# A change to a kernel

A Trainium2 kernel in raw Bass. Each change is traced through the code before it is run; then its result is given, and at the end why.

## The inputs

From the reference program:

~~~python
kernel_name = 'mk_decoder_preln_d1_seqx_r4_b667c4'
~~~

The reference program's inputs, by name, type and shape:

~~~text
x: float32 [4, 512, 256]
ctx_1024: float32 [4, 1601, 256]
L0_attn_Wz_f: float32 [256, 256]
L0_attn_bz_f: float32 [256]
L0_attn_Wh_f: float32 [256, 256]
L0_attn_bh_f: float32 [256]
L0_attn_Wz_b: float32 [256, 256]
L0_attn_bz_b: float32 [256]
L0_attn_Wh_b: float32 [256, 256]
L0_attn_bh_b: float32 [256]
L0_attn_W_out: float32 [512, 256]
L0_attn_b_out: float32 [256]
L0_xattn_Wq: float32 [256, 256]
L0_xattn_Wk: float32 [256, 256]
L0_xattn_Wv: float32 [256, 256]
L0_ffn_Wq: float32 [256, 512]
L0_ffn_bq: float32 [512]
L0_ffn_bn_gamma: float32 [64]
L0_ffn_bn_beta: float32 [64]
L0_ffn_sub_key0: float32 [32, 32]
L0_ffn_sub_key1: float32 [32, 32]
L0_ffn_expert_down: float32 [256, 256]
L0_ffn_expert_up: float32 [256, 256]
~~~

## The kernel

This version passes the check below. Parts that the changes do not touch are left out, as marked.

~~~python
import itertools
import concourse.bass as bass
from concourse import mybir
from contextlib import ExitStack
F32 = mybir.dt.float32
F32R = mybir.dt.float32r
ALU = mybir.AluOpType
ACT = mybir.ActivationFunctionType
AX = mybir.AxisListType
P = 128
BATCH, SEQ, D = 4, 512, 256
TOKENS = BATCH * SEQ
TPB = SEQ // P
TILES = TOKENS // P
DC = D // P
# ... lines 16 to 23 left out
HEADS, QD = 8, 64
HALF = QD // 2
KEYS, TOPK, EXPERTS = 32, 4, 256
QC = HEADS * QD // P
# ... lines 28 to 30 left out
class Stage:
# ... lines 32 to 37 left out
    def sem(self, name):
        return self.sems.enter_context(self.nc.semaphore(f"{self.name}_{name}"))
# ... lines 40 to 54 left out
def split_products(pe, out, pairs):
    n = len(pairs)
    for i, ((lh, ll), (rh, rl)) in enumerate(pairs):
        pe.matmul(out, lh, rh, start=(i == 0), stop=False)
        pe.matmul(out, lh, rl, start=False, stop=False)
        last = pe.matmul(out, ll, rh, start=False, stop=(i == n - 1))
    return last
def rstd_tail(dve, link, ve, root, y, t, u, rstd):
    link(dve.reciprocal(y, root))
    link(dve.tensor_tensor(t, y, y, ALU.mult))
    link(dve.scalar_tensor_tensor(out=u, in0=t, scalar=-0.5, in1=ve, op0=ALU.mult, op1=ALU.mult))
    return dve.scalar_tensor_tensor(out=rstd, in0=u, scalar=1.5, in1=y, op0=ALU.add, op1=ALU.mult)
def stage_gru(nc, keep, d, ctx, sems):
# ... lines 68 to 70 left out
    st = Stage(nc, ctx, "gru", sems)
    LEFT = keep["moments_left"]
    ZB = 3
# ... lines 74 to 89 left out
    stats = st.sb("stats", [P, TILES, 6])
# ... lines 91 to 95 left out
    pP = keep["pQ"]
    pOs = [bank.rearrange("p (t d) -> p t d", d=D) for bank in (keep["pR"][:, DC], keep["pA"][:])]
    GATES = ("Wz_f", "Wh_f", "Wz_b", "Wh_b")
    ld_x0 = [st.sem(f"ld_x0{t}") for t in range(TPB)]
    ld_x = [st.sem(f"ld_x{b}") for b in range(BATCH)]
    ld_w = [st.sem(f"ld_{n}") for n in GATES]
    ld_wa, ld_wv, ld_bias, ld_bout, ld_wout = (
        st.sem(n) for n in ("ld_wa", "ld_wv", "ld_bias", "ld_bout", "ld_wout"))
    xn0_ready, x0T_mm, x0Th_ready, x0Tl_ready, mhalf_set = (
        st.sem(n) for n in ("xn0_ready", "x0T_mm", "x0Th_ready", "x0Tl_ready", "mhalf_set"))
    dve_chain, ident_set, ident_ready, table_set = (st.sem(n) for n in ("dve_chain", "ident_set", "ident_ready", "table_set"))
    ve_ready, root_ready, nbias_ready = st.sem("ve_ready"), st.sem("root_ready"), st.sem("nbias_ready")
    half_ready, offset1_ready, offset_ready = st.sem("half_ready"), st.sem("offset1_ready"), st.sem("offset_ready")
    wh_ready, wl_pool, wl_dve = st.sem("wh_ready"), st.sem("wl_pool"), st.sem("wl_dve")
    prep_mm, prep_hi, prep_lo = st.sem("prep_mm"), st.sem("prep_hi"), st.sem("prep_lo")
    xn_ready, xT_mm, xTh_ready, xTl_ready = (st.sem(n) for n in ("xn_ready", "xT_mm", "xTh_ready", "xTl_ready"))
    proj_mm, gates, g_ready, zg_ready, h_ready = (
        st.sem(n) for n in ("proj_mm", "gates", "g_ready", "zg_ready", "h_ready"))
    ve2_ready, q0_mm, q0_high, q0_low = (st.sem(n) for n in ("ve2_ready", "q0_mm", "q0_high", "q0_low"))
    xb_ready, out_mm, x2_ready = st.sem("xb_ready"), st.sem("out_mm"), st.sem("x2_ready")
    ld_piece = [st.sem(f"ld_piece{n}") for n in range(RAW)]
    piece_hi, piece_lo, pad_set = st.sem("piece_hi"), st.sem("piece_lo"), st.sem("pad_set")
# ... lines 118 to 151 left out
    def gpsimd(pool):
# ... lines 153 to 187 left out
        for b in range(BATCH):
            for u in range(UNITS):
# ... lines 190 to 208 left out
                for t in biased(b, u):
                    xb = x_all[:, b * TPB + t]
                    pool.tensor_tensor(xb, xb, bout[:], ALU.add).then_inc(xb_ready, 1)
        piece_lows(range(LATE, BATCH * UNITS))
    def scalar(act):
# ... lines 214 to 231 left out
        def normalise(b, tiles):
# ... lines 233 to 238 left out
            elif b > 2:
# ... lines 240 to 296 left out
    def vector(dve):
        chained = [0]
        def link(ins):
            chained[0] += 1
            ins.then_inc(dve_chain, 1)
            dve.wait_ge(dve_chain, chained[0])
        def moments(tiles, out, stat):
            for t in tiles:
                last = dve.bn_stats(stat[:, t], x_all[:, t])
            link(last)
            for t in tiles:
                last = dve.bn_aggr(out[:, t], stat[:, t])
            link(last)
# ... lines 310 to 320 left out
        def variances(b):
# ... lines 322 to 324 left out
            moments(range(b * TPB, (b + 1) * TPB), mv1, stats)
# ... lines 326 to 328 left out
            dve.tensor_scalar(ve[:, b * TPB:(b + 1) * TPB], mv1[:, b * TPB:(b + 1) * TPB, 1], LN_EPS, None,
                              ALU.add).then_inc(ve_ready, 1)
        for t in range(TPB):
            dve.wait_ge(ld_x0[t], 16)
            last = dve.bn_stats(stats[:, t], x_all[:, t])
        link(last)
        for t in range(TPB):
            last = dve.bn_aggr(mv1[:, t], stats[:, t])
        link(last)
        dve.tensor_scalar(ve[:, 0:TPB], mv1[:, 0:TPB, 1], LN_EPS, None, ALU.add).then_inc(ve_ready, 1)
# ... lines 339 to 349 left out
        dve.tensor_scalar(bias_half[:], bias[:], 0.5, None, ALU.add).then_inc(half_ready, 1)
        variances(1)
        weight_low(2)
        def candidate(n):
# ... lines 354 to 358 left out
            dve.scalar_tensor_tensor(out=g[:, u % 2], in0=hp, scalar=bias_half[:, 2 * way + 1, ch:ch + 1],
                                     in1=sg[:, u % 2], op0=ALU.add, op1=ALU.max).then_inc(g_ready, 1)
        dve.wait_ge(half_ready, 1)
        candidate(0)
        def scan(b, u):
# ... lines 364 to 368 left out
            keepg, add = c[:, n % ZB], z[:, n % ZB]
            if u >= DC:
                keepg, add = c[:, n % ZB, ::-1], z[:, n % ZB, ::-1]
            dve.tensor_tensor_scan(hT[:, b % 2, u], keepg, add, 0.0, ALU.mult, ALU.add).then_inc(h_ready, 1)
        def residual(b, half):
# ... lines 374 to 376 left out
            dve.tensor_tensor(xb, pOs[half], xb, ALU.add).then_inc(x2_ready, 1)
        def new_moments(b):
            dve.wait_ge(x2_ready, 2 * (b + 1))
            tiles = slice(b * TPB, (b + 1) * TPB)
            moments(range(b * TPB, (b + 1) * TPB), mv2, stats2)
            dve.tensor_scalar(nmean[:, tiles], mv2[:, tiles, 0], -1.0, None, ALU.mult)
            dve.tensor_scalar(ve[:, tiles], mv2[:, tiles, 1], LN_EPS, None, ALU.add).then_inc(ve2_ready, 1)
# ... lines 384 to 417 left out
    def tensor(pe):
# ... lines 419 to 432 left out
        def first_projection():
            cols, out = slice(0, P), pP[:, 0]
            pe.wait_ge(wh_ready, 1)
            for k in range(DC):
                pe.wait_ge(x0Th_ready, k + 1)
                pe.matmul(out, wh[:, 0, k, cols], xTh[:, 0, k], start=(k == 0), stop=False)
            pe.wait_ge(wl_dve, 1)
            for k in range(DC):
                pe.matmul(out, wl[:, 0, k, cols], xTh[:, 0, k], start=False, stop=False)
            for k in range(DC):
                pe.wait_ge(x0Tl_ready, k + 1)
                last = pe.matmul(out, wh[:, 0, k, cols], xTl[:, 0, k], start=False, stop=(k == DC - 1))
# ... lines 445 to 468 left out
        def first_queries():
            pe.wait_ge(xTl_ready, BATCH)
            for c in range(DC):
                split_products(pe, pT[:, c], [
# ... lines 473 to 481 left out
        for b in range(BATCH):
            if b >= 1:
                pe.wait_ge(xTl_ready, b)
            for j in range(2 * UNITS):
# ... lines 486 to 496 left out
                cols = slice(ch * P, (ch + 1) * P)
                if n in (1, 2 * DC, 2 * DC + 1):
                    pe.wait_ge(wh_ready, 2 * way + m + 1)
                    for i, part in enumerate(((wh, xTh), (wh, xTl), (wl, xTh))):
# ... lines 501 to 504 left out
                        for k in range(DC):
                            last = pe.matmul(pP[:, n % 4], part[0][:, 2 * way + m, k, cols], part[1][:, 0, k],
# ... lines 507 to 512 left out
                split_products(pe, pP[:, n % 4], [
                    ((wh[:, 2 * way + m, k, cols], wl[:, 2 * way + m, k, cols]),
# ... lines 515 to 522 left out
def stage_attention(nc, keep, d, ctx, sems):
# ... lines 524 to 577 left out
    st = Stage(nc, ctx, "att", sems)
    rstd3, mhalf = keep["rstd3"], keep["mhalf"]
    xT1, key, bq = keep["qT0"], keep["key"], keep["bq"]
# ... lines 581 to 588 left out
    stats = st.sb("stats", [P, TILES, 6])
# ... lines 590 to 595 left out
    pS, pA, pR = keep["pQ"], keep["pA"], keep["pR"]
    gru = keep["gru"]
    LASTB, UNITS = BATCH - 1, 2 * DC
    dve_chain, xn_ready = st.sem("dve_chain"), st.sem("xn_ready")
    root_ready, ve_ready, root3_ready, ve3_ready = (
        st.sem(n) for n in ("root_ready", "ve_ready", "root3_ready", "ve3_ready"))
    ld_piece = [st.sem(f"ld_piece{n}") for n in range(RAW)]
    piece_hi, piece_lo, pad_set = st.sem("piece_hi"), st.sem("piece_lo"), st.sem("pad_set")
    bank_full, bank_high, bank_free = st.sem("bank_full"), st.sem("bank_high"), st.sem("bank_free")
    score_mm, max_ready, exp_ready, rinv_ready = (st.sem(n) for n in ("score_mm", "max_ready", "exp_ready", "rinv_ready"))
    value_mm, value_high, value_low, x3_ready = (st.sem(n) for n in ("value_mm", "value_high", "value_low", "x3_ready"))
    zeroed, ld_key, ld_bq = st.sem("zeroed"), st.sem("ld_key"), st.sem("ld_bq")
    query_mm, query_read = st.sem("query_mm"), st.sem("query_read")
    keep["att"] = {"query_mm": query_mm, "query_read": query_read, "x3_ready": x3_ready, "root3_ready": root3_ready,
# ... lines 610 to 636 left out
        bank = pR[:, n % RING]
# ... lines 638 to 646 left out
    def wait_overwrite(eng, it):
# ... lines 648 to 650 left out
        elif kind == "X" and a >= 2:
            eng.wait_ge(bank_full, place[("Q", a - 1, DC - 1)] + 1)
        elif kind == "Q" and a >= 2:
            eng.wait_ge(score_mm, KB * TPB * (a - 1))
        elif kind == "P" and a >= 2:
            eng.wait_ge(value_mm, NG * (a // 2 * 2 - 1) + i + 1)
    def sync(sp):
# ... lines 658 to 662 left out
        sp.dma_start(bq[:], d["fbq"]).then_inc(ld_bq, 16)
# ... lines 664 to 698 left out
    def scalar(act):
# ... lines 700 to 715 left out
        def query(j):
# ... lines 717 to 719 left out
            if j < EVICTED:
                act.wait_ge(query_mm, j + 1)
                act.activation(keep["raw"][:, j], pS[:, j], ACT.Identity, bias=bq[:, j:j + 1]).then_inc(query_read, 1)
# ... lines 723 to 728 left out
        for g in range(TILES + 3):
# ... lines 730 to 732 left out
            for it in SLOTS[g]:
# ... lines 734 to 745 left out
                elif it[0] == "F":
                    query(it[2])
                elif it[0] == "V":
                    values_high(it[1] // 2)
                elif it[0] in "XQP":
# ... lines 751 to 754 left out
    def vector(dve):
# ... lines 756 to 760 left out
        def link(ins):
            dve.wait_ge(dve_chain, note(ins))
        def normalise(b):
# ... lines 764 to 769 left out
            for t in range(TPB):
                i = (b % BATCH) * TPB + t
                mv, by = (mv2, rstd) if b < BATCH else (mv3, rstd3)
                last = dve.tensor_scalar(xn[:, t], x_all[:, i], mv[:, i, 0:1], by[:, i:i + 1],
# ... lines 774 to 781 left out
        def output(g):
            n = place[("O", g, 0)]
            dve.wait_ge(bank_full, n + 1)
            dve.scalar_tensor_tensor(out=x_all[:, g], in0=pR[:, n % RING, 0:D], scalar=rinv[:, g % TPB:g % TPB + 1],
                                     in1=x_all[:, g], op0=ALU.mult, op1=ALU.add).then_inc(bank_free, 1)
# ... lines 787 to 792 left out
        def new_moments(g):
            dve.wait_ge(bank_free, place[("O", g, 0)] + 1)
            link(dve.bn_stats(stats[:, g], x_all[:, g]))
            dve.bn_aggr(mv3[:, g], stats[:, g]).then_inc(x3_ready, 1)
        def row_max(g):
# ... lines 798 to 809 left out
            link(dve.tensor_reduce(tmax[:, h:h + 1], mx[:, h], AX.X, ALU.max))
            dve.tensor_scalar(nmax[:, h:h + 1], tmax[:, h:h + 1], -ATT_SCALE, None, ALU.mult).then_inc(max_ready, 1)
        def left_moments(b):
            dve.wait_ge(gru["x2_ready"], 2 * (b + 1))
            left = range(b * TPB, (b + 1) * TPB)
            for t in left:
                last = dve.bn_stats(stats[:, t], x_all[:, t])
            link(last)
            for t in left:
                last = dve.bn_aggr(mv2[:, t], stats[:, t])
            link(last)
        def last_residual(half):
# ... lines 822 to 824 left out
            dve.tensor_tensor(x_all[:, a:a + 2], gru["pO"][half], x_all[:, a:a + 2], ALU.add)\
                .then_inc(gru["x2_ready"], 1)
        for g in range(TILES + 3):
            if 0 <= g - 1 < TILES:
                h = (g - 1) % 2
                dve.wait_ge(exp_ready, 2 * g)
                link(dve.tensor_tensor(rowsum[:, h:h + 1], part[:, h, 0:1], part[:, h, 1:2], ALU.add))
# ... lines 832 to 839 left out
            for it in SLOTS[g]:
# ... lines 841 to 844 left out
                elif it[0] == "S":
                    new_moments(it[1])
                elif it[0] == "V":
                    values_low(it[1] // 2)
                elif it[0] in "XQP":
                    low(it)
            if g == 2:
                left_moments(3)
                dve.tensor_scalar(ve[:, 2 * TPB:], mv2[:, 2 * TPB:, 1], LN_EPS, None, ALU.add).then_inc(ve_ready, 1)
# ... lines 854 to 857 left out
            if TPB < g < TILES and g % TPB == 3:
                a = g - 3 - TPB
                dve.wait_ge(x3_ready, a + TPB)
                dve.tensor_scalar(ve3[:, a:a + TPB], mv3[:, a:a + TPB, 1], LN_EPS, None, ALU.add)\
                    .then_inc(ve3_ready, 1)
    def tensor(pe):
# ... lines 864 to 881 left out
        def scores(g):
# ... lines 883 to 888 left out
            for j in range(KB):
# ... lines 890 to 898 left out
                split_products(pe, pS[:, j, 0:e - a], [
                    (tuple(q[:, k, t * P:(t + 1) * P] for q in qT[b % 2]),
                     (cTh[b % 2][:, k, a:e], cTl[b % 2][:, k, a:e])) for k in range(DC)]).then_inc(score_mm, 1)
        def item(it):
# ... lines 903 to 922 left out
            if kind == "F":
# ... lines 924 to 927 left out
                cols = slice(i * P, (i + 1) * P)
                split_products(pe, pS[:, i], [
                    ((keep["wqh"][:, k, cols], keep["wql"][:, k, cols]), (xT[0][:, k], xT[1][:, k]))
                    for k in range(DC)]).then_inc(query_mm, 1)
# ... lines 932 to 942 left out
            elif kind == "Q":
                pe.wait_ge(bank_free, place[("X", a, DC - 1)] + 1)
                last = split_products(pe, bank, [
                    ((Mh[:, k, i * P:(i + 1) * P], Ml[:, k, i * P:(i + 1) * P]), (xT[0][:, k], xT[1][:, k]))
                    for k in range(DC)])
            elif kind == "P":
# ... lines 949 to 953 left out
            else:
                pe.wait_ge(value_low, a // 2 + 1)
                cols = slice(a % 2 * P, (a % 2 + 1) * P)
                last = split_products(pe, bank[:, 0:D], [
                    ((vT[0][:, k, cols], vT[1][:, k, cols]), (WvTh[:, k], WvTl[:, k])) for k in range(DC)])
# ... lines 959 to 969 left out
def stage_ffn(nc, keep, d, ctx, sems):
    x_all, ident, mv3, rstd3, mhalf = (keep[n] for n in ("x", "ident", "mv3", "rstd3", "mhalf"))
    raw, pQ, key, bq = (keep[n] for n in ("raw", "pQ", "key", "bq"))
# ... lines 973 to 987 left out
    QS = BATCH * QC
    ES = BATCH * DC
    st = Stage(nc, ctx, "ffn", sems)
    att = keep["att"]
    for n in ("wqh", "wql"):
        st.sb(n, [P, DC, QC * P], F32R)
    st.sb("down", [P, DC, D])
    down = keep["down"]
    dnh, dnl = (st.sb(n, [P, DC, D], F32R) for n in ("dnh", "dnl"))
# ... lines 997 to 1003 left out
    pair = st.sb("pair", [P, P])
# ... lines 1005 to 1008 left out
    qT = st.sb("qT", [P, QC, TOKENS - SEQ])
    gT = st.sb("gT", [P, DC, TOKENS])
    xTs = [keep["xT0"], keep["qT0"]] + [[st.sb(f"xT{b}{n}", [P, DC, SEQ], F32R) for n in "hl"] for b in range(2, BATCH)]
    stats = st.sb("stats", [P, QS, 6])
    mv, avg = st.sb("mv", [P, 2]), st.sb("avg", [P, 2])
    nmean, diff, bve, brstd = (st.sb(n, [P, 1]) for n in ("nmean", "diff", "bve", "brstd"))
    bn = st.sb("bn", [P, 2])
    sq = st.sb("sq", [P, 2, QC, COLS])
# ... lines 1017 to 1026 left out
    first = st.sb("first", [P, 2, PER, HEADS, FIRSTS])
    prod = st.sb("prod", [P, PB, HEADS, EXPERTS])
    hT = st.sb("hT", [P, 2, DC, P])
    pT = pW = st.ps("pT", [P, DC, SEQ])
    pO, pS = pQ[:, 0:2], pQ[:, 2:4]
    pK = pN = st.ps("pK", [P, SEQ])
    pB = st.ps("pB", [P, SEQ])
    ny = pB[:, 128:128 + MOST]
    total = pB[:, 256:256 + PER * HALVES].rearrange("p (h s) -> p h s", s=2)
    inv = pB[:, 320:320 + PER * HALVES].rearrange("p (h s) -> p h s", s=2)
    lead = pB[:, 384:384 + PER * HEADS * FIRSTS].rearrange("p (t h i) -> p t h i", t=PER, i=FIRSTS)
    def query(c, a, e):
        return raw[:, c, a:e] if a < SEQ else qT[:, c, a - SEQ:e - SEQ]
    def expert_bank(m):
        return (pT[:, 0], pT[:, 1], pO[:, 0], pO[:, 1])[m % 4]
    ld_small, ld_up = st.sem("ld_small"), st.sem("ld_up")
    pair_ready, const_ready, dve_chain = (st.sem(n) for n in ("pair_ready", "const_ready", "dve_chain"))
    ve3_ready, rstd3_ready, k2_ready, kinv_ready, bve_ready, brstd_ready = (
        st.sem(n) for n in ("ve3_ready", "rstd3_ready", "k2_ready", "kinv_ready", "bve_ready", "brstd_ready"))
    down_high, down_low = st.sem("down_high"), st.sem("down_low")
    keyn_ready, key_mm, key_ready = st.sem("keyn_ready"), st.sem("key_mm"), st.sem("key_ready")
    xn_ready, xT_mm, xTh_ready, xTl_ready = (st.sem(n) for n in ("xn_ready", "xT_mm", "xTh_ready", "xTl_ready"))
    query_mm, query_read, expert_mm, expert_read, gelu_ready = (
        st.sem(n) for n in ("query_mm", "query_read", "expert_mm", "expert_read", "gelu_ready"))
    mv_ready, avg_mm, bn_ready = st.sem("mv_ready"), st.sem("avg_mm"), st.sem("bn_ready")
    sq_ready, sq_pool, norm_mm, n2_ready, nroot_ready, ninv_ready = (
        st.sem(n) for n in ("sq_ready", "sq_pool", "norm_mm", "n2_ready", "nroot_ready", "ninv_ready"))
    q_ready_dve, q_ready_pool, q_ready_act = (st.sem(n) for n in ("q_ready_dve", "q_ready_pool", "q_ready_act"))
    score_mm, s_ready, raised, top_ready, e_ready, picked_ready, near_ready = (
        st.sem(n) for n in ("score_mm", "s_ready", "raised", "top_ready", "e_ready", "picked_ready", "near_ready"))
    weights_ready, rest_ready, prod_done, pool_chain, part_pool, part_act, part_dve, weight_mm, h_ready, out_mm = (
        st.sem(n) for n in ("weights_ready", "rest_ready", "prod_done", "pool_chain", "part_pool", "part_act", "part_dve", "weight_mm",
                            "h_ready", "out_mm"))
    y_ready, y_added, stored = st.sem("y_ready"), st.sem("y_added"), st.sem("stored")
    x_high, x_low = st.sem("x_high"), st.sem("x_low")
    def wait_output(eng, i):
        if i < ADDED:
            eng.wait_ge(y_ready, i + 1)
        else:
            eng.wait_ge(y_added, i - ADDED + 1)
# ... lines 1067 to 1073 stand in the diff
        if n == 0 and c < ACT_CHUNKS:
            eng.wait_ge(sq_ready, c + 1)
        elif n < 2:
            eng.wait_ge(sq_pool, QC * n + c + 1 - ACT_CHUNKS)
        else:
            eng.wait_ge(sq_ready, ACT_CHUNKS + QC * (n - 2) + c + 1)
    def wait_query(eng, n, chunks):
        if n < FIRST_POOL:
            eng.wait_ge(q_ready_dve, QC * n + chunks)
        elif n < FIRST_ACT:
            eng.wait_ge(q_ready_pool, QC * (n - FIRST_POOL) + chunks)
        else:
            eng.wait_ge(q_ready_act, QC * (n - FIRST_ACT) + chunks)
    def weights_at(i):
        if i == 0:
            return 1
        return i // PER + 2 if i < LASTS else LASTS // PER + 2 + i - LASTS
    def last_sum(c):
        return (pW[:, (TILES - 1) % 2], pN)[c][:, 0:P]
    def outer(eng, i, a, b, factor=None):
        n, t = i // PER, i % PER
# ... lines 1095 to 1100 left out
    def wait_attention(eng):
        eng.wait_ge(att["query_mm"], QC)
# ... lines 1103 to 1114 left out
    def gpsimd(pool):
# ... lines 1116 to 1123 left out
        pool.memset(pair[:], 0.0).then_inc(pair_ready, 1)
        pool.memset(group_of[:], 0.0).then_inc(const_ready, 1)
        for n, off in enumerate((0, QD, -QD)):
            pool.wait_ge(pair_ready, n + 1)
            pool.affine_select(out=pair[:], in_=pair[:], compare_op=ALU.not_equal, fill=0.5, base=off,
                               pattern=[[-1, P]], channel_multiplier=1).then_inc(pair_ready, 1)
        pool.wait_ge(const_ready, 3)
        pool.wait_ge(pair_ready, 4)
        for q in range(4):
            pool.memset(group_of[q * HALF:(q + 1) * HALF, q:q + 1], 1.0).then_inc(const_ready, 1)
        pool.wait_ge(const_ready, 7)
        pool.tensor_copy(identr[:], ident[:]).then_inc(x_low, 1)
        for b in range(HALVED // TPB):
            tiles = slice(b * TPB, (b + 1) * TPB)
            pool.tensor_copy(xh[:, tiles], x_all[:, tiles]).then_inc(x_high, 1)
            pool.wait_ge(x_high, b + 1)
            for i in range(b * TPB, (b + 1) * TPB):
                pool.tensor_tensor(xl[i], x_all[:, i], xh[:, i].bitcast(F32), ALU.subtract).then_inc(x_low, 1)
        pool.wait_ge(bve_ready, 1)
        pool.tensor_tensor(brstd[:], bve[:], mhalf[:], ALU.pow).then_inc(brstd_ready, 1)
        pool.wait_ge(bn_ready, 1)
        for c in range(ACT_CHUNKS, QC):
# ... lines 1146 to 1152 stand in the diff
            for c in range(QC):
                q = query(c, n * COLS, (n + 1) * COLS)
                pool.tensor_scalar(q, q, bn[:, 0:1], bn[:, 1:2], ALU.mult, ALU.add).then_inc(q_ready_pool, 1)
        def selected(i):
            pool.wait_ge(picked_ready, i + 1)
            pool.tensor_tensor(near[:, (i // PER) % 2, i % PER], e[:, (i // PER) % 2, i % PER, :, REST:PAIR],
                               picked[:, i % 2], ALU.subtract).then_inc(near_ready, 1)
        def products(i, half):
            n, t = i // PER, i % PER
            if half == 0:
                pool.wait_ge(weights_ready, weights_at(i))
                if i >= PB:
                    pool.wait_ge(weight_mm, i - PB + 1)
                outer(pool, i, 0, HEADS // 2).then_inc(prod_done, 1)
            else:
                outer(pool, i, HEADS // 2, HEADS).then_inc(prod_done, 1)
        def part(i):
            pool.wait_ge(weights_ready, weights_at(i))
            pool.wait_ge(weight_mm, i - PB + 1)
            if i < TILES - 1:
                outer(pool, i, 0, SPLIT[i][0]).then_inc(part_pool, 1)
# ... lines 1174 to 1176 left out
            for h in range(1, SPLIT[i][0]):
                pool.wait_ge(pool_chain, h)
                added = pool.tensor_tensor(one, one, prod[:, i % PB, h], ALU.add)
                added.then_inc(pool_chain if h < SPLIT[i][0] - 1 else part_pool, 1)
        selected(0)
        for i in range(0, LASTS, PER):
            products(i, 0)
            if i == 0:
                selected(1)
            products(i, 1)
            selected(i + PER)
            products(i + 1, 0)
            selected(i + PER + 1)
            if i + 1 not in SPLIT:
                products(i + 1, 1)
        for i in range(LASTS, TILES):
            part(i)
    def scalar(act):
        def high(b):
            act.wait_ge(xT_mm, b - 1)
            for k in range(DC):
                last = act.activation(xTs[b][0][:, k], pT[:, k], ACT.Copy)
            last.then_inc(xTh_ready, 1)
        def evict(n):
            b, j = n // QC, n % QC
            if n >= QC:
                act.wait_ge(query_mm, n - QC + 1)
            act.activation(query(j, b * SEQ, (b + 1) * SEQ), pQ[:, n % 4], ACT.Identity,
                           bias=bq[:, j:j + 1]).then_inc(query_read, 1)
        def gelu(m):
            b, c = m // DC, m % DC
            act.wait_ge(expert_mm, m + 1)
            act.activation(gT[:, c, b * SEQ:(b + 1) * SEQ], expert_bank(m), ACT.Gelu).then_inc(gelu_ready, 1)
        for n in range(EVICTED, QC):
            act.wait_ge(att["query_mm"], n + 1)
            evict(n)
        wait_attention(act)
        act.wait_ge(att["ld_key"], 112)
        for b in range(1, BATCH):
            for j in range(QC):
                evict(b * QC + j)
                if j == 1 and b + 1 < BATCH:
                    high(b + 1)
            if b == 1:
                act.activation(dnh[:], down[:], ACT.Copy).then_inc(down_high, 1)
        def expert_raw(m):
            b, c = m // DC, m % DC
            act.wait_ge(expert_mm, m + 1)
            act.activation(gT[:, c, b * SEQ:(b + 1) * SEQ], expert_bank(m), ACT.Copy).then_inc(expert_read, 1)
        def late_gelu(m):
            b, c = m // DC, m % DC
# ... lines 1228 to 1234 stand in the diff
                q = query(c, n * COLS, (n + 1) * COLS)
                act.activation(q, q, ACT.Identity, scale=bn[:, 0:1], bias=bn[:, 1:2])\
                    .then_inc(q_ready_act, 1)
        def squared(n):
            if n >= 2:
                act.wait_ge(norm_mm, n - 1)
            else:
                act.wait_ge(bn_ready, 1)
            for c in range(QC if n else ACT_CHUNKS):
                q = query(c, n * COLS, (n + 1) * COLS)
                if n >= 1:
                    wait_query(act, n, c + 1)
                    act.activation(sq[:, n % 2, c], q, ACT.Square).then_inc(sq_ready, 1)
                else:
                    act.activation(sq[:, 0, c], q, ACT.Square, scale=bn[:, 0:1], bias=bn[:, 1:2])\
                        .then_inc(sq_ready, 1)
        def norm_roots(k):
            act.wait_ge(n2_ready, k + 1)
            m = len(BATCHES[k]) * PER * HALVES
            act.activation(nroot[:, 0:m], n2[:, 0:m], ACT.Sqrt).then_inc(nroot_ready, 1)
        def exponentials(i):
# ... lines 1256 to 1268 left out
            n, t = i // PER, i % PER
            act.wait_ge(weights_ready, weights_at(i))
            if i == 0:
                act.wait_ge(const_ready, 3)
            if n >= 2:
                act.wait_ge(weight_mm, i - 2 * PER + 1)
            act.activation(spare[:, n % 2, t], share[:, n % 2, t], ACT.Copy, scale=-1.0,
                           accum_out=rest[:, n % 2, t, P - 1:P]).then_inc(rest_ready, 1)
        def head_products(i):
            n, t = i // PER, i % PER
            act.wait_ge(weights_ready, weights_at(i))
            act.wait_ge(weight_mm, i - PB + 1)
            for h in range(*SPLIT[i]):
                for j in range(FIRSTS):
                    last = act.activation(prod[:, i % PB, h, j * KEYS:(j + 1) * KEYS],
                                          near[:, n % 2, t, h, FIRSTS:NEAR], ACT.Copy,
                                          scale=first[:, n % 2, t, h, j:j + 1])
            last.then_inc(part_act, 1)
        squared(0)
        gelu(EARLY_GELU - 1)
        norm_roots(0)
# ... lines 1290 to 1297 stand in the diff
                exponentials(i + 1)
            if t == 0:
                if i == PER:
                    expert_raw(ES - 1)
# ... lines 1302 to 1307 stand in the diff
                squared(n + 3)
            if i == TILES - 1:
                head_products(LASTS - 1)
            if i - WEIGH - 1 >= 0:
# ... lines 1312 to 1324 stand in the diff
        read_output(ADDED - 1)
        head_products(LASTS + 1)
        leftover(LASTS + 1)
    def vector(dve):
        chained, lead_at = [0], [0]
        def note(ins):
            ins.then_inc(dve_chain, 1)
            chained[0] += 1
            return chained[0]
        def need(count):
            dve.wait_ge(dve_chain, count)
        def link(ins):
            need(note(ins))
        def normalise(b):
            for t in range(TPB):
                i = b * TPB + t
                last = dve.tensor_scalar(xn[:, b % 2, t], x_all[:, i], mv3[:, i, 0:1], rstd3[:, i:i + 1],
                                         ALU.subtract, ALU.mult)
            last.then_inc(xn_ready, 1)
        def low(b):
            dve.wait_ge(xTh_ready, b - 1)
            for k in range(DC):
# ... lines 1347 to 1352 stand in the diff
        wait_attention(dve)
        dve.wait_ge(att["ld_key"], 112)
        dve.tensor_scalar(ve3[:], mv3[:, TILES - TPB:, 1], LN_EPS, None, ALU.add).then_inc(ve3_ready, 1)
        normalise(2)
        for n in range(QC):
            moments(n)
        for b in range(1, BATCH):
            for j in range(QC):
                last = moments(b * QC + j)
                if j == 1 and b + 1 < BATCH:
                    low(b + 1)
                    if b == 1:
                        dve.wait_ge(rstd3_ready, 1)
                        normalise(3)
                    else:
                        dve.wait_ge(down_high, 1)
                        dve.tensor_tensor(dnl[:], down[:], dnh[:].bitcast(F32), ALU.subtract).then_inc(down_low, 1)
                if j == 1 and b == BATCH - 1:
                    dve.wait_ge(key_mm, 1)
                    dve.tensor_copy(keyT[:], pK[:, 0:P]).then_inc(key_ready, 1)
            if b == 1:
                link(dve.tensor_tensor(keysq[:], key[:], key[:], ALU.mult))
                link(dve.tensor_reduce(ku[:], keysq[:], AX.X, ALU.add))
                dve.tensor_scalar(k2[:], ku[:], NORM_EPS ** 2, None, ALU.max).then_inc(k2_ready, 1)
            if b == 2:
                dve.wait_ge(kinv_ready, 1)
                dve.tensor_scalar(keyn[:], key[:], kinv[:], None, ALU.mult).then_inc(keyn_ready, 1)
        link(last)
        dve.bn_aggr(mv[:], stats[:]).then_inc(mv_ready, 1)
        dve.wait_ge(avg_mm, 1)
        dve.tensor_scalar(avg[:, 1:2], pB[:, 1:2], BN_EPS, None, ALU.add)
        dve.tensor_scalar(nmean[:], pB[:, 0:1], -1.0, None, ALU.mult)
        link(dve.tensor_tensor(diff[:], mv[:, 0:1], pB[:, 0:1], ALU.subtract))
        dve.tensor_scalar(bve[:], diff[:], diff[:], avg[:, 1:2], ALU.mult, ALU.add).then_inc(bve_ready, 1)
        dve.wait_ge(ld_small, 16)
        dve.wait_ge(brstd_ready, 1)
        link(dve.tensor_tensor(bn[:, 0:1], affine[:, 0:1], brstd[:], ALU.mult))
        dve.tensor_scalar(bn[:, 1:2], bn[:, 0:1], nmean[:], affine[:, 1:2], ALU.mult, ALU.add).then_inc(bn_ready, 1)
        dve.wait_ge(bn_ready, 1)
        def normed():
            for c in (*range(ACT_CHUNKS, QC), *range(ACT_CHUNKS)):
# ... lines 1394 to 1399 stand in the diff
            m = len(BATCHES[k]) * PER * HALVES
            a = BATCHES[k][0] * PER * HALVES
            dve.wait_ge(norm_mm, BATCHES[k][-1] + 1)
            dve.tensor_scalar(n2[:, 0:m], pN[:, a:a + m], NORM_EPS ** 2, None, ALU.max).then_inc(n2_ready, 1)
        def inverse_norm_steps(k):
            m = len(BATCHES[k]) * PER * HALVES
            yy, t, u = ny[:, 0:m], nt[:, 0:m], nu[:, 0:m]
            dve.wait_ge(nroot_ready, k + 1)
            a = note(dve.reciprocal(yy, nroot[:, 0:m]))
            yield
            need(a)
            a = note(dve.scalar_tensor_tensor(out=t, in0=n2[:, 0:m], scalar=-0.5, in1=yy, op0=ALU.mult,
                                              op1=ALU.mult))
            yield
            need(a)
            a = note(dve.tensor_tensor(u, t, yy, ALU.mult))
            yield
            need(a)
            to = ninv[:, BATCHES[k][0] * PER:(BATCHES[k][-1] + 1) * PER].rearrange("p t g -> p (t g)")
            dve.scalar_tensor_tensor(out=to, in0=u, scalar=1.5, in1=yy, op0=ALU.add,
                                     op1=ALU.mult).then_inc(ninv_ready, 1)
# ... lines 1421 to 1448 left out
        def weight_steps(n, a=0, e=PER):
# ... lines 1450 to 1453 left out
            rows = slice(a * HEADS, e * HEADS)
            by = inv[:, rows].rearrange("p (t h) s -> p t h s", h=HEADS)
            shares = share[:, h, a:e, 0:HEADS * FIRSTS].rearrange("p t (h i) -> p t h i", i=FIRSTS)
            c = note(dve.tensor_reduce(total[:, rows], lists, AX.X, ALU.add))
# ... lines 1458 to 1466 left out
                                       ALU.mult))
            yield
            need(c)
            dve.tensor_tensor(first[:, h, a:e], shares, by[:, :, :, 0:1].broadcast_to(part), ALU.mult)\
                .then_inc(weights_ready, 1)
            if n * PER + e > LASTS - 1:
                dve.wait_ge(weights_ready, weights_at(n * PER + e - 1))
                lead_at[0] = note(dve.tensor_copy(lead[:, a:e], first[:, h, a:e]))
            yield
        def shared_products(i):
            n, t = i // PER, i % PER
            dve.wait_ge(weights_ready, weights_at(i))
            dve.wait_ge(weight_mm, i - PB + 1)
            need(lead_at[0])
            if i < TILES - 1:
                outer(dve, i, SPLIT[i][1], HEADS, lead[:, t]).then_inc(part_dve, 1)
                return
            link(outer(dve, i, SPLIT[i][1], HEADS, lead[:, t]))
            a, m, e = SPLIT[i][1], (SPLIT[i][1] + HEADS) // 2, HEADS
            link(dve.tensor_tensor(prod[:, i % PB, a:m], prod[:, i % PB, a:m], prod[:, i % PB, m:e], ALU.add))
            dve.tensor_tensor(prod[:, i % PB, a], prod[:, i % PB, a], prod[:, i % PB, a + 1], ALU.add)\
# ... lines 1488 to 1495 stand in the diff
                for c in range(DC):
                    dve.tensor_tensor(hT[:, i % 2, c], last_sum(c), gT[:, c, i * P:(i + 1) * P], ALU.mult)\
                        .then_inc(h_ready, 1)
                return
# ... lines 1500 to 1506 stand in the diff
        scaled(1)
        for i in range(TILES):
            n, t = i // PER, i % PER
            if t == 0:
                norm_batch = [k for k in range(2, len(BATCHES)) if n + 2 == BATCHES[k][-1]]
                steps = itertools.chain(weight_steps(n - 1, 1 if n == 1 else 0) if n >= 1 else iter(()),
                                        *(inverse_norm_steps(k) for k in norm_batch if i > 2))
            if i == 1:
                steps = weight_steps(0, 0, 1)
            if i == TILES - 1:
                steps = itertools.islice(final := weight_steps(n, 0, 1), 2)
            if 3 <= i + 1 < TILES:
                scaled(i + 1)
            dve.wait_ge(e_ready, 2 * i + 1)
            largest(i, 1, steps)
            if t == 0 and i > 2:
                for k in norm_batch:
                    squares(k)
            if i >= WEIGH:
                weigh(i - WEIGH)
# ... lines 1527 to 1529 left out
            if i == 0:
                squares(1)
            for _ in steps:
                pass
            if i == 2:
                squares(2)
# ... lines 1536 to 1549 left out
        shared_products(LASTS + 1)
        weigh(LASTS)
        for i in range(ADDED, TILES):
            if i == LASTS:
                weigh(LASTS + 1)
            dve.wait_ge(out_mm, i + 1)
            dve.tensor_tensor(x_all[:, i], pO[:, i % 2, 0:D], x_all[:, i], ALU.add).then_inc(y_added, 1)
    def tensor(pe):
        def transposes(b):
            pe.wait_ge(xn_ready, b - 1)
            if b >= 3:
                pe.wait_ge(xTl_ready, b - 2)
            for k in range(DC):
                for t in range(TPB):
                    last = pe.transpose(pT[:, k, t * P:(t + 1) * P], xn[:, b % 2, t, k * P:(k + 1) * P],
                                        ident[:])
            last.then_inc(xT_mm, 1)
        def expert_product(m):
            b, c = m // DC, m % DC
            if m < 2:
# ... lines 1570 to 1580 stand in the diff
                pe.wait_ge(n2_ready, k)
            for c in range(QC):
                wait_squares(pe, n, c)
                for t in range(PER):
                    a = (n * PER + t) * HALVES + 4 * c
                    last = pe.matmul(pN[:, a:a + 4], sq[:, n % 2, c, t * P:(t + 1) * P], group_of[:], start=True, stop=True)
            last.then_inc(norm_mm, 1)
        def scores(i):
            wait_query(pe, i // PER, QC)
            if i >= 2:
                pe.wait_ge(s_ready, i - 1)
            for c in range(QC):
                q = q0[:, c, i * P:(i + 1) * P] if i < PER else query(c, i * P, (i + 1) * P)
                last = pe.matmul(pS[:, i % 2, c * P:(c + 1) * P], q, keyT[:], start=True, stop=True)
            last.then_inc(score_mm, 1)
        def add_rest(i, to):
            pe.wait_ge(rest_ready, i + 1)
            return pe.matmul(to, rest[:, i // PER % 2, i % PER], ident[:], start=False, stop=True, is_transpose=True)
        def sum_heads(i):
            if i >= 2:
                pe.wait_ge(h_ready, i - 1)
# ... lines 1602 to 1628 left out
        def mix(i):
            if i >= 2:
                wait_output(pe, i - 2)
            else:
                pe.wait_ge(expert_read, ES - EARLY_GELU)
# ... lines 1634 to 1637 left out
            elif i < ADDED:
# ... lines 1639 to 1646 left out
        def dense(count):
            pe.wait_ge(expert_read, ES - EARLY_GELU)
            for m in range(count):
                pe.matmul(pO[:, 1], wqh[:, m % DC, 0:P], xTs[BATCH - 1][0][:, m % DC], start=True, stop=True)
        pe.wait_ge(att["bank_free"], att["last_x"])
        pe.wait_ge(att["query_read"], EVICTED)
        for b in range(1, BATCH):
            if b >= 2:
                pe.wait_ge(xTl_ready, b - 1)
            for j in range(QC):
                n = b * QC + j
                if n - 3 - EVICTED > 0:
                    pe.wait_ge(query_read, n - 3 - EVICTED)
                split_products(pe, pQ[:, n % 4], [
                    ((wqh[:, k, j * P:(j + 1) * P], wql[:, k, j * P:(j + 1) * P]),
                     (xTs[b][0][:, k], xTs[b][1][:, k])) for k in range(DC)]).then_inc(query_mm, 1)
                if j == 1 and b + 1 < BATCH:
                    transposes(b + 1)
                if j == 1 and b == BATCH - 1:
                    pe.wait_ge(keyn_ready, 1)
                    pe.transpose(pK[:, 0:P], keyn[:], ident[:]).then_inc(key_mm, 1)
# ... lines 1668 to 1689 stand in the diff
        for i in range(TILES):
            n, t = i // PER, i % PER
            if 4 <= i + 2 < TILES:
                scores(i + 2)
            if i == SUM + 1:
                dense(9)
            if t == 0 and 3 <= n + 2 < GROUPS:
                norms(n + 2)
            if WEIGH + 1 <= i:
# ... lines 1699 to 1705 stand in the diff
        mix(TILES - WEIGH - 1)
        for i in range(LASTS - 1, TILES - 1):
            sum_heads(i)
            mix(i - 1)
        sum_last()
        mix(TILES - 2)
        mix(TILES - 1)
    return sync, gpsimd, scalar, vector, tensor
def halves(at, keep, i):
    for n in ("cTh", "cTl"):
        keep.setdefault(n, []).append(at.sb(f"{n}{i}", [P, DC, CPAD], F32R))
    for n in ("cNh", "cNl"):
        keep.setdefault(n, []).append(at.sb(f"{n}{i}", [P, CT, D], F32R))
def program(nc, d):
    with ExitStack() as ctx:
        st = Stage(nc, ctx, "keep")
        keep = {"x": st.sb("x", [P, TILES, D]), "ident": st.sb("ident", [P, P]), "mv2": st.sb("mv2", [P, TILES, 2]),
                "mv3": st.sb("mv3", [P, TILES, 2]), "moments_left": BATCH - 2}
        for n in ("Mh", "Ml", "WvTh", "WvTl"):
            keep[n] = st.sb(n, [P, DC, D], F32R)
        keep["rstd3"] = st.sb("rstd3", [P, TILES])
        keep["mhalf"] = st.sb("mhalf", [P, 1])
        keep["key"] = st.sb("key", [P, P])
        keep["bq"] = st.sb("bq", [P, QC])
# ... lines 1730 to 1732 left out
        keep["pQ"] = st.ps("pQ", [P, 4, SEQ])
        with ExitStack() as late:
            over = Stage(nc, late, "over")
            for n in ("wqh", "wql"):
                keep[n] = over.sb(n, [P, DC, QC * P], F32R)
# ... lines 1738 to 1801 left out
~~~

## The check

Each version is built for the chip and then run in the instruction-level simulator with its race detector on. The run must end, and the outputs must be finite and agree with the reference within bounds. A version can fail by a data race, a semaphore race, a deadlock, NaN or inf, wrong values, a read of memory that it has not written, or a refusal by the build. The simulator fills memory that was never written with NaN and refuses most reads of bytes that still belong to an earlier tile.

## Change 1, to the kernel above

~~~diff
--- before.py
+++ after.py
@@ -1067,7 +1067,7 @@
     FIRST_POOL, FIRST_ACT = 2, 4
     LASTS = TILES - PER
     SPLIT = {LASTS - 1: (HEADS // 2, HEADS - 2), LASTS: (HEADS - 5, HEADS - 4), LASTS + 1: (HEADS - 5, HEADS - 4)}
-    EARLY_GELU = 4
+    EARLY_GELU = 3
     ACT_CHUNKS = 2
     ADDED = TILES - WEIGH
     def wait_squares(eng, n, c):
@@ -1146,7 +1146,7 @@
             pool.wait_ge(q_ready_dve, c - ACT_CHUNKS + 1)
             pool.tensor_tensor(sq[:, 0, c], q0[:, c], q0[:, c], ALU.mult).then_inc(sq_pool, 1)
         for c in range(QC):
-            pool.wait_ge(q_ready_dve, QC + QC)
+            pool.wait_ge(q_ready_dve, QC + c + 1)
             q = query(c, COLS, 2 * COLS)
             pool.tensor_tensor(sq[:, 1, c], q, q, ALU.mult).then_inc(sq_pool, 1)
         for n in range(FIRST_POOL, FIRST_ACT):
@@ -1228,7 +1228,7 @@
             act.wait_ge(expert_read, m - EARLY_GELU + 1)
             g = gT[:, c, b * SEQ:(b + 1) * SEQ]
             act.activation(g, g, ACT.Gelu).then_inc(gelu_ready, 1)
-        for m in range(EARLY_GELU - 1):
+        for m in range(DC):
             gelu(m)
         def normed(n):
             for c in range(QC):
@@ -1290,8 +1290,9 @@
         exponentials(0)
         exponentials(1)
         norm_roots(1)
+        expert_raw(EARLY_GELU)
         squared(2)
-        expert_raw(EARLY_GELU)
+        expert_raw(EARLY_GELU + 1)
         for i in range(TILES):
             n, t = i // PER, i % PER
             if 2 <= i + 1 < TILES:
@@ -1302,6 +1303,8 @@
                 for k in range(2, len(BATCHES)):
                     if n + 2 == BATCHES[k][-1]:
                         norm_roots(k)
+                        if k == 3:
+                            late_gelu(EARLY_GELU)
             if t == 1 and n + 3 < GROUPS:
                 if n + 3 >= FIRST_ACT:
                     normed(n + 3)
@@ -1312,13 +1315,13 @@
                 read_output(i - WEIGH - 1)
             if i == 1:
                 leftover(0)
-                for m in range(EARLY_GELU + 1, ES - 1):
+                for m in range(EARLY_GELU + 2, ES - 1):
                     expert_raw(m)
             if t == 0 and n >= 1:
                 for j in range(1 if n == 1 else i - PER, i):
                     leftover(j)
             if i == PER * BATCHES[-1][-1] - 2 * PER:
-                for m in range(EARLY_GELU, ES):
+                for m in range(EARLY_GELU + 1, ES):
                     late_gelu(m)
         head_products(LASTS)
         leftover(LASTS)
@@ -1347,6 +1350,11 @@
                 last = dve.tensor_tensor(xTs[b][1][:, k], pT[:, k], xTs[b][0][:, k].bitcast(F32), ALU.subtract)
             last.then_inc(xTl_ready, 1)
         def moments(n):
+            if n == QS - 1:
+                dve.wait_ge(query_mm, QS - QC)
+                link(dve.bn_stats(stats[:, n], pQ[:, n % 4]))
+                means = stats[:, n, 1:6:3]
+                return dve.tensor_scalar(means, means, bq[:, n % QC:n % QC + 1], None, ALU.add)
             if n >= EVICTED:
                 dve.wait_ge(query_read, n - EVICTED + 1)
             return dve.bn_stats(stats[:, n], query(n % QC, n // QC * SEQ, (n // QC + 1) * SEQ))
@@ -1394,6 +1402,8 @@
                 dve.tensor_scalar(q0[:, c], query(c, 0, COLS), bn[:, 0:1], bn[:, 1:2], ALU.mult, ALU.add)\
                     .then_inc(q_ready_dve, 1)
             for c in range(QC):
+                if c == QC // 2:
+                    squares(0)
                 q = query(c, COLS, 2 * COLS)
                 dve.tensor_scalar(q, q, bn[:, 0:1], bn[:, 1:2], ALU.mult, ALU.add).then_inc(q_ready_dve, 1)
         def squares(k):
@@ -1488,8 +1498,8 @@
                 .then_inc(part_dve, 1)
         def weigh(i):
             dve.wait_ge(weight_mm, i + 1)
-            if i % (2 * TPB) == 0:
-                dve.wait_ge(gelu_ready, EARLY_GELU if i == 0 else ES)
+            if i % TPB == 0 and i <= 2 * TPB:
+                dve.wait_ge(gelu_ready, (EARLY_GELU, EARLY_GELU + 1, ES)[i // TPB])
             if i >= 2:
                 dve.wait_ge(out_mm, i - 1)
             if i == TILES - 1:
@@ -1500,7 +1510,6 @@
             dve.tensor_tensor(hT[:, i % 2], pW[:, i % 2, 0:DC * P].rearrange("p (c n) -> p c n", n=P),
                               gT[:, :, i * P:(i + 1) * P], ALU.mult).then_inc(h_ready, 1)
         normed()
-        squares(0)
         for _ in inverse_norm_steps(0):
             pass
         scaled(0)
@@ -1570,11 +1579,22 @@
                 pe.wait_ge(xTl_ready, BATCH - 2)
             elif m < 4:
                 pe.wait_ge(query_read, QS - 4 + m - 2 + 1 - EVICTED)
+            elif m < 4 + EARLY_GELU:
+                pe.wait_ge(gelu_ready, m - 3)
             else:
-                pe.wait_ge(gelu_ready, m - 3)
-            split_products(pe, expert_bank(m), [
-                ((dnh[:, k, c * P:(c + 1) * P], dnl[:, k, c * P:(c + 1) * P]), (xTs[b][0][:, k], xTs[b][1][:, k]))
-                for k in range(DC)]).then_inc(expert_mm, 1)
+                pe.wait_ge(expert_read, m - 3 - EARLY_GELU)
+            out, cols = expert_bank(m), slice(c * P, (c + 1) * P)
+            xs = xTs[b]
+            pe.matmul(out, dnh[:, 0, cols], xs[0][:, 0], start=True, stop=False)
+            pe.matmul(out, dnh[:, 0, cols], xs[1][:, 0], start=False, stop=False)
+            if m == 1:
+                pe.wait_ge(pair_ready, 4)
+                pe.wait_ge(mv_ready, 1)
+                pe.matmul(pB[:, 0:2], pair[:], mv[:], start=True, stop=True).then_inc(avg_mm, 1)
+            pe.matmul(out, dnl[:, 0, cols], xs[0][:, 0], start=False, stop=False)
+            pe.matmul(out, dnh[:, 1, cols], xs[0][:, 1], start=False, stop=False)
+            pe.matmul(out, dnh[:, 1, cols], xs[1][:, 1], start=False, stop=False)
+            pe.matmul(out, dnl[:, 1, cols], xs[0][:, 1], start=False, stop=True).then_inc(expert_mm, 1)
         def norms(n):
             k = [n in b for b in BATCHES].index(True)
             if k >= 1 and n == BATCHES[k][0]:
@@ -1668,22 +1688,19 @@
         pe.wait_ge(down_low, 1)
         expert_product(0)
         expert_product(1)
-        pe.wait_ge(pair_ready, 4)
-        pe.wait_ge(mv_ready, 1)
-        pe.matmul(pB[:, 0:2], pair[:], mv[:], start=True, stop=True).then_inc(avg_mm, 1)
         expert_product(2)
-        expert_product(3)
         pe.wait_ge(const_ready, 7)
         pe.wait_ge(key_ready, 1)
         norms(0)
         pe.wait_ge(query_read, QS - EVICTED)
         scores(0)
         scores(1)
+        expert_product(3)
         expert_product(4)
         norms(1)
         scores(2)
         scores(3)
-        for m in range(EARLY_GELU + 1, ES):
+        for m in range(EARLY_GELU + 2, ES):
             expert_product(m)
         norms(2)
         pe.wait_ge(ld_up, 16)
@@ -1699,7 +1716,7 @@
                 mix(i - WEIGH - 1)
             if 0 <= i - SUM:
                 if i == SUM:
-                    pe.wait_ge(expert_read, DC)
+                    pe.wait_ge(expert_read, DC + 1)
                 sum_heads(i - SUM)
             if i == SUM:
                 dense(4)
~~~

### Trace

1. The hunks in order.
- `EARLY_GELU` 4→3: shifts the counts of `gelu_ready` and `expert_read`.
- Pool squares of group 1 wait `QC + c + 1` instead of 8; touches `sq[:, 1]` and `sq_pool`.
- Early gelus become `range(DC)`.
- ACT gets `expert_raw(3)` before `squared(2)` and `expert_raw(4)` after it.
- `late_gelu(3)` follows `norm_roots(3)`; the raw copies become 5..6 and the late gelus 4..7.
- `moments(15)` reads PSUM bank `pQ[:, 3]` and adds `bq` to two entries of `stats`.
- `squares(0)` moves inside `normed()`; touches `n2` and `pN`.
- `weigh` waits at i = 0, 4, 8.
- `expert_product` is unrolled, the `pB` average goes inside m = 1, and m = 7 has a new wait.
- PE order: `expert_product(3)` after the first scores; the tail range starts at 5.
- The wait at `SUM` becomes `DC + 1`.

2. Expert banks. `expert_bank` gives pT0, pT1, pO0, pO1 for m%4, and ES = 8. PE emits 0, 1, 2, then norms(0), scores(0), scores(1), then 3, 4, and later 5, 6, 7, so `expert_mm` still counts in m order. For reuse, m=4 waits `gelu_ready` 1 (gelu 0 read pT0), m=5 waits 2 and m=6 waits 3 (gelu 2 read pO0). m=7 waits `expert_read` 7-3-3 = 1, the raw copy of m=3 out of pO1. Each wait names the right reader.

3. Raw and late counts. ACT increments `expert_read` for m=3,4,5,6,7 as 1..5. `late_gelu(m)` waits `m - EARLY_GELU + 1`: m=3 needs 1, m=7 needs 5. `mix` and `dense` wait `ES - EARLY_GELU` = 5, all of them. `sum_heads(0)` overwrites pT0, and pT1 follows; their last expert users are m=4 (count 2) and m=5 (count 3). `DC + 1` = 3 covers both.

4. `weigh`. Tile i reads `gT` columns of batch i//4, experts 2b and 2b+1. At i=0, 3 covers m=0,1. At i=4, 4 covers m=2 and `late_gelu(3)`. At i=8, 8 covers the rest. The tuple index goes no higher than 2, because of `i <= 2 * TPB`. Is `late_gelu(3)` issued before DVE can block in `weigh(4)`? It follows `norm_roots(3)`, which waits `n2_ready` 4. On DVE `squares(k)` stands ahead of `weigh(i - WEIGH)` in its iteration. The values of `BATCHES` and `WEIGH` are left out. The passing code has k from 2 upwards with `squares(2)` at i=2, so BATCHES[2] ends at group 3 if PER is 2; k=3 would then end at a later group. No cycle shows in the printed lines.

5. Does m=7's new wait close a loop? `norms(2)` stands after expert 7 on PE. Expert 7 needs `expert_raw(3)`, which follows `norm_roots(1)` on ACT. That needs `squares(1)` on DVE at i=0, hence `norms(1)`, `scaled(0)`, `scaled(1)` and `exponentials(0)`. PE issues `norms(1)` and scores 0 to 3 before expert 5. `expert_raw(3)` precedes `squared(2)`, which `norms(2)` needs. Had it stood behind a wait for `norms(2)` there would be a cycle; it does not.

6. Average inside m=1. PE stops in expert 1 on `pair_ready` 4 and `mv_ready` 1. Pool reaches the first without any later PE work. DVE reaches `bn_aggr` after the queries, `key_mm` and `down_high`, all of which PE or ACT issued earlier. ACT waits in `gelu(1)` for `expert_mm` 2, and no DVE step before `mv_ready` needs that. Does the inner `start=True` spoil the open group? By the Trainium skill's PSUM page it clears only the bank it writes. `pB` is its own tensor, while expert 1 is in pT1. The six products keep the order of `split_products` and both slices k = 0, 1.

7. `squares(0)` in `normed()`. By c = 2, DVE has issued q0 for all four chunks. `norms(0)` needs `sq_ready` 1, 2 (ACT after `bn_ready`) and `sq_pool` 1, 2 (pool after `q_ready_dve` 1, 2). PE issues it after expert 2, and m=2 needs only ACT evictions. It does not need group 1, so DVE's wait on `norm_mm` 1 is met. `def squares` runs before the call `normed()`. `norms(1)` waits `n2_ready` 1 before writing bank `pN`. `inverse_norm_steps(0)` waits `nroot_ready` 1, which follows `n2_ready`. This closes.

8. Pool wait. DVE increments 5, 6, 7, 8 for c = 0..3 of group 1, and pool reads chunk c at `4 + c + 1`. DVE does not write that chunk again here. The last wait is 8, as before.

9. `moments(15)`. `query_mm` counts 12 products, n = 4..15, so `QS - QC` = 12 is the completion of n=15 in `pQ[:, 3]`. `bn_stats` reads 512 fp32 from PSUM, one tensor input, output in SBUF. `link` makes DVE wait before the in-place add. `1:6:3` picks entries 1 and 4, the two means if each triple is count, mean, spread; a constant bias shifts the mean and leaves the spread alone. `bq[:, 3:4]` matches `evict(15)`. DVE has already waited on `query_read`, which ACT raises only after reading `bq`. The returned instruction is linked before `bn_aggr`.

10. Who overwrites `pQ[:, 3]`? `scores(1)` writes `pS[:, 1]`, after `wait_query` on `q_ready_dve` 4, behind the linked `bn_stats`. That orders the read. Who relied on DVE's dropped wait for eviction 15? It writes chunk 3 of batch 3, groups 6 and 7, normalised by ACT itself. PE waits `query_read, QS - EVICTED` before scores(0), and ACT then depends on the scores through `exponentials`. Ordered.

11. Can ACT's `evict(15)` and DVE's `bn_stats` read the same bank together? Yes: both start on `query_mm` 12 and nothing separates them. The Trainium skill's PSUM page says that reads by two engines in one bank and quadrant collide on silicon, read against read included. For the check, both are reads, so neither changes what the other sees; whether its bank-conflict test counts two reads is not shown. This stays a risk.

12. Weighing. Counts, bank reuse, initialisation and the order of waits hold in the printed lines. The riskiest new access is the DVE read of `pQ[:, 3]`. Its write is closed by `dve.wait_ge(query_mm, QS - QC)` and its overwrite by `wait_query` before `scores(1)`; only the read-read overlap remains open. The second risk is the unseen position of k = 3. The forecast is a pass, with a bank conflict as the likeliest failure.

Verdict before the run: it passes the check (chance of passing: 77 in 100).

### Result

The version failed with a data race.

~~~text
PsumBankConflict: PSUM bank conflict (core 0): Activation READ(keep_pQ) and the earlier DVE READ(keep_pQ) both use PSUM bank 3, partitions 0-31, and nothing orders them: the earlier instruction is DVE instruction #456 and engine Activation is only synchronized with DVE instructions through #451.
Prior Instruction I-2660 : DVE BNStats wait:S[ffn_query_mm]>=12 out=[dt.float32@ffn_stats_set+90:[[96, 128], [1, 6]]] in=[dt.float32@keep_pQ_set+1536:[[2048, 128], [1, 512]]]  update:S[ffn_dve_chain]++1
Current Instruction I-1391 : ACT Activation wait:S[ffn_query_mm]>=12 out=[dt.float32@ffn_qT_set+5632:[[6144, 128], [1, 512]]] in=[dt.float32@keep_pQ_set+1536:[[2048, 128], [1, 512]], dt.float32@keep_bq_set+3:[[4, 128], [1, 1]], 1, 0] func=ActivationFunctionType.Identity  update:S[ffn_query_read]++1
~~~

## Trying a fix

Step 11 found it: DVE #456, `bn_stats` of `moments(15)`, and ACT's `evict(15)` both wait only `query_mm` 12 and read `pQ` at 1536, bank 3; ACT knows DVE through #451. ACT must wait for the read; letting DVE wait would restore the eviction wait that the change removed.

~~~diff
--- before.py
+++ after.py
@@ -1202,4 +1202,6 @@
             if n >= QC:
                 act.wait_ge(query_mm, n - QC + 1)
+            if n == QS - 1:
+                act.wait_ge(mv_ready, 1)
             act.activation(query(j, b * SEQ, (b + 1) * SEQ), pQ[:, n % 4], ACT.Identity,
                            bias=bq[:, j:j + 1]).then_inc(query_read, 1)
@@ -1353,5 +1355,6 @@
             if n == QS - 1:
                 dve.wait_ge(query_mm, QS - QC)
-                link(dve.bn_stats(stats[:, n], pQ[:, n % 4]))
+                dve.bn_stats(stats[:, n], pQ[:, n % 4]).then_inc(mv_ready, 1)
+                dve.wait_ge(mv_ready, 1)
                 means = stats[:, n, 1:6:3]
                 return dve.tensor_scalar(means, means, bq[:, n % QC:n % QC + 1], None, ALU.add)
@@ -1590,5 +1593,5 @@
             if m == 1:
                 pe.wait_ge(pair_ready, 4)
-                pe.wait_ge(mv_ready, 1)
+                pe.wait_ge(mv_ready, 2)
                 pe.matmul(pB[:, 0:2], pair[:], mv[:], start=True, stop=True).then_inc(avg_mm, 1)
             pe.matmul(out, dnl[:, 0, cols], xs[0][:, 0], start=False, stop=False)
~~~

`mv_ready` becomes 1 after the PSUM read and 2 after `bn_aggr`, so ACT reads bank 3 second and PE still waits for the aggregate. The second increment follows the counted one on DVE. No loop forms: `moments(15)` needs evictions only up to 14, and the keys and `down_high` come earlier. Remaining risks are a left-out user of `mv_ready` and the unseen place of `late_gelu(3)`; both look small. Chance of passing: 86 in 100.

The patched version passed the check.

The run confirms the order on `mv_ready`: DVE's read, then ACT's eviction, with PE held to the second increment for the average; the patched version was not run on a chip. It cures the fault and keeps the statistics ahead of the eviction. It gives up the overlap of those two reads, which the bank does not allow. No second place to mend shows, and no run tested the change's other hunks alone.

## Why change 1 failed

The deciding rule is in the message and in the Trainium skill's PSUM page: two engines may not access one bank and quadrant at once, reads against reads included. Before the change `moments(15)` waited on `query_read` and read ACT's SBUF copy, so it did not read the bank.

A chip can be harmed: the page measured ScalarE-read with VectorE-read raising `PSUM_COLLISION` and mostly returning wrong data when the streams overlap.

The trace in hindsight. Step 11 found the pair and rightly said that it collides on silicon, then left it open for the check with "both are reads, so neither changes what the other sees". That premise is false for PSUM: the page cited in the same step says that colliding readers mostly get wrong data, and the check counts two reads as a conflict. Whether the check counts two reads was treated as unknown and weighed towards a pass, although the page names this pairing as an error. Step 12 saw the overlap still open and forecast a pass all the same; its claim that the order of waits holds in the printed lines is false for this pair.

Step 10 asked who had relied on DVE's dropped wait for eviction 15, but looked only at later users of the data. The removed wait on `query_read` had also put DVE's statistics after ACT's read of the bank; without it nothing orders the new bank read against that eviction.

The other counts recomputed, among them `expert_read` 1 for m = 7 and 5 for `mix`, agree with the code, and the patched version passed with them unchanged.

To carry over. When a change moves a VectorE read from an SBUF copy to the PSUM bank that ScalarE evicts, look for an order between the two reads. Both waiting on the same matmul count does not order them, and read against read in one bank and quadrant is a conflict. The same holds for any accesses, reads or writes, by two different engines among TensorE, VectorE and ScalarE to one bank and quadrant.
